# A change to a kernel

A Trainium2 kernel in raw Bass. Each change is traced through the code before it is run; then its result is given, and at the end why.

## The inputs

From the reference program:

~~~python
kernel_name = 'mk_decoder_postln_d1_seqx_r4_ea8e71'
~~~

The reference program's inputs, by name, type and shape:

~~~text
x: float32 [32, 256, 256]
ctx_1024: float32 [32, 256, 256]
mask_Bx1x1xS2_ik0: int32 [32, 1, 1, 256]
L0_attn_wq: float32 [256, 256]
L0_attn_wk: float32 [256, 256]
L0_attn_wv: float32 [256, 256]
L0_xattn_Wq: float32 [256, 256]
L0_xattn_bq: float32 [256]
L0_xattn_Wk: float32 [256, 256]
L0_xattn_bk: float32 [256]
L0_xattn_Wv: float32 [256, 256]
L0_xattn_bv: float32 [256]
L0_xattn_Wo: float32 [256, 256]
L0_xattn_bo: float32 [256]
L0_ffn_router_w: float32 [256, 8]
L0_ffn_router_b: float32 [8]
L0_ffn_w1: float32 [8, 256, 1024]
L0_ffn_b1: float32 [8, 1024]
L0_ffn_w2: float32 [8, 1024, 256]
L0_ffn_b2: float32 [8, 256]
~~~

## The kernel

This version passes the check below. Parts that the changes do not touch are left out, as marked.

~~~python
import functools
from contextlib import ExitStack
import numpy as np
import concourse.bass as bass
from concourse import mybir
F32 = mybir.dt.float32
BF16 = mybir.dt.bfloat16
U32 = mybir.dt.uint32
I32 = mybir.dt.int32
ALU = mybir.AluOpType
ACT = mybir.ActivationFunctionType
AX = mybir.AxisListType
P = 128
D = 256
H = 16
R = D // H
S = 256
T2 = S // P
KD = D // P
STRIP = 32
MASK_ROW, MAX_ROW = R, R + 1
SCORE_ROWS, SHIFT_ROWS = R + 1, R + 2
# ... lines 23 to 25 left out
HG = 4
GROUPS_OF_4 = H // HG
DUOS = H // 2
S_BANKS, W_BANKS = 2, 4
SELF, CROSS = 0, 1
Q, K = 0, 1
# ... lines 32 to 35 left out
TOKENS = 32 * S
CAP = -(-32 * S * 5 // (E * 4))
ROWS = E * CAP
SKIP = 4 * ROWS
CT = 5
# ... lines 41 to 47 left out
ROW = D + 2
# ... lines 49 to 52 left out
        self.sem, self.per = sem, per
    def count(self, b, k=None):
        return b * self.per + (self.per if k is None else k)
# ... lines 56 to 58 left out
class Drams:
    def __init__(self):
        self.slots = self.sums = self.image = None
    def make(self, nc):
        self.slots = nc.dram_tensor("slot_rows_dram", (ROWS, ROW), F32).ap()
        self.sums = nc.dram_tensor("sums_dram", (TOKENS + SPARE * P, D), F32).ap()
        self.image = nc.dram_tensor("stack_image_dram", (P, GROUPS_OF_4, 2, S), F32).ap()
DRAMS = Drams()
# ... lines 67 to 78 left out
def attend(nc, first_weights, x_rows, x_cols, ctx_cols, mask_cols, w_self, w_cross, biases, tables, router, x2_out,
           slots, logits, NB):
    ctx = ExitStack()
    DRAMS.make(nc)
    with ctx:
        def sb(name, shape, dt=F32):
            return ctx.enter_context(nc.sbuf_tensor(name, shape, dt))
        def steps(name, per):
            return Steps(ctx.enter_context(nc.semaphore(name)), per)
        def both(name, per_self, per_cross=None):
            return [steps(name + "_self", per_self), steps(name + "_cross", per_cross or per_self)]
        wqk = [sb(f"wqk{t}", [P, KD, 2 * D]) for t in (SELF, CROSS)]
        wv = [sb(f"wv{t}", [P, KD, D]) for t in (SELF, CROSS)]
        wo = sb("wo", [P, KD, D])
        rw = sb("rw", [P, KD, 8])
        rb = sb("rb", [P, 8])
        bias_qk = sb("bias_qk", [P, 2 * D])
        bias_v = sb("bias_v", [P, D])
        bias_o = sb("bias_o", [P, D])
        turn_weights = sb("turn_weights", [P, KD, 2, 2, P])
# ... lines 99 to 105 stand in the diff
        hidden_f = sb("hidden_f", [P, 32 * T2])
        mask_all = sb("mask_all", [P, 32, T2, 2])
        mask_now = sb("mask_now", [P, T2, 2])
        src = [sb("xT", [P, KD, S]), sb("ctxT", [P, KD, S])]
        x_res = sb("x_res", [P, T2, D])
        qk = sb("qk", [P, 2, 2, S])
        rot = sb("rot", [P, 2, 2, S])
        turned = sb("turned", [P, 2, 2, S])
        keys = sb("keys", [P, T2, D])
        padded = sb("padded", [P, T2, 2, H, STRIP])
        stack = [sb(f"stack{t}", [P, 2, GROUPS_OF_4, S]) for t in (SELF, CROSS)]
        val = [sb(f"val{t}", [P, T2, H, 32]) for t in (SELF, CROSS)]
        smax = [sb(f"smax{t}", [P, T2 * H]) for t in (SELF, CROSS)]
        nrows = [[sb(f"nrows{t}{half}", [H, P]) for half in range(2)] for t in (SELF, CROSS)]
        prob = sb("prob", [P, H, 2 * S])
        outT = [sb(f"outT{t}", [P, 4, S]) for t in (SELF, CROSS)]
        rden = sb("rden", [P, T2, H])
# ... lines 123 to 131 left out
        x1T = sb("x1T", [P, KD, S])
        att2 = sb("att2", [P, T2, D])
        attT = sb("attT", [P, KD, S])
# ... lines 135 to 137 left out
        x2T = sb("x2T", [P, KD, S])
# ... lines 139 to 147 left out
        gate = sb("gate", [P, TOP, T2])
        pick = sb("pick", [P, TOP, T2, E])
        chosen = sb("chosen", [P, T2, E], BF16)
        base = sb("base", [P, TOP, T2])
        carry = sb("carry", [P, E])
        pos = sb("pos", [P, T2, E])
        at_pos = sb("at_pos", [P, TOP, T2, E])
        own = sb("own", [P, TOP, T2])
        slot_f = sb("slot_f", [P, TOP, T2])
        beyond = sb("beyond", [P, TOP, T2])
        slot_u = sb("slot_u", [P, TOP, T2], U32)
        token = sb("token", [P, T2])
        expert = sb("expert", [P, E])
        count_i = sb("count_i", [P, SPARE], I32)
        token_i = sb("token_i", [P, T2], I32)
        expert_i = sb("expert_i", [P, E], I32)
        upto_f = sb("upto_f", [P, P])
# ... lines 165 to 170 stand in the diff
        load_first = steps("load_first", 4 * 16)
        load_w = steps("load_w", 12 * 16)
        src_in = both("src_in", 16)
        res_in = steps("res_in", 16)
# ... lines 175 to 181 stand in the diff
        rope_made = steps("rope_made", 1)
        written = [steps("written_" + part, 2 * 16) for part in "qk"]
        stack_in = [steps("stack_in_" + half, 2 * 16) for half in "01"]
        filled = steps("filled", 7)
        masks = steps("masks", 4)
        zeroed = steps("zeroed", 2)
        tables_made = steps("tables_made", 6)
        top = steps("top", 5)
        grew = steps("grew", 1)
        shared = steps("shared", 2)
        chose = steps("chose", 4)
        count_mm = steps("count_mm", 1)
        count_ev = steps("count_ev", 2)
        slotted = steps("slotted", 8)
        owned = steps("owned", 1)
        rows_sent = steps("rows_sent", TOP)
        gone = steps("gone", 16 * TOP * T2)
# ... lines 199 to 204 left out
        turned_made = steps("turned_made", 2)
        pad = steps("pad", 5)
        tr_mm = steps("tr_mm", 4)
        tr_ev = steps("tr_ev", 4)
# ... lines 209 to 221 left out
        proj_mm = steps("proj_mm", 1)
        x1b_made = steps("x1b_made", 1)
        x2T_mm = steps("x2T_mm", 1)
        x2T_ev = steps("x2T_ev", 1)
        r_mm = steps("r_mm", 1)
        r_ev = steps("r_ev", 1)
        fences = {e: ctx.enter_context(nc.semaphore("fence_" + e)) for e in ("pool", "dve")}
        def slots_of(emit, eng):
            def step(i):
                emit(i, SELF, CROSS, i, i - 2)
                emit(i, CROSS, SELF, i - 1, i)
            for i in range(NB + 3):
                step(i)
        def there(b):
            return not isinstance(b, int) or 0 <= b < NB
        def score_tile(X, bX, Y, bY, m):
            return ps_e if m % 2 == 1 and not there(bY) else ps_s
        def shift_tile(X, bX, Y, bY, m):
            return ps_s if m % 2 == 1 and not there(bX) else ps_e
        def before(T, b):
            other = b - 2 if T == SELF else b + 1
            return min(other, NB - 1) if isinstance(other, int) else other
        def by_head(a, t):
            return a[:, t, :].rearrange("p (m r) -> p m r", r=R)
        def max_columns(X, p):
# ... lines 247 to 253 stand in the diff
                ("out_rows", CROSS, 1, -2), ("stack_q", CROSS, 1, -1), ("project", SELF, 1, 1), ("pv", SELF, 0, 0),
                ("max_rows", CROSS, 0, -1), ("count", CROSS, 0, -3), ("values", CROSS, 0, -1), ("columns", CROSS, 0, -2),
                ("project_out", CROSS, 0, -2)]
        bank_of = {use[:3]: n % W_BANKS for n, use in enumerate(uses)}
        def bank(name, T, k=0):
            return bank_of[name, T, k]
        def work(name, T, k=0):
            return ps_w[:, bank(name, T, k), :]
        def reader(name, T, b, k=0):
            return {
                "pv": (pv_ev[T], b, k + 1), "out_rows": (ln[T], b, 2 + 2 * k), "values": (v_ev[T], b, 1),
                "columns": (col_ev[T], b, 1), "project_out": (ln[CROSS], b, 5), "x2_columns": (x2T_ev, b, 1),
                "route": (r_ev, b, 1), "count": (count_ev, b, 2),
                "project": (qk_ev[T], b, (k + 1) * qk_ev[T].per // T2), "max_rows": (neg_ev[T], b, k + 1),
                "stack_k": (tr_ev, b, 2 * k + 1), "stack_q": (tr_ev, b, 2 * k + 2),
            }[name]
        block = ctx.enter_context(nc.Block())
        def load_src(sp, T, b):
            cols = (x_cols, ctx_cols)[T]
            if isinstance(b, int) and b == 0:
                a = cols[0:1]
            else:
                a = cols[bass.ds(b, 1)]
            sp.dma_start(src[T][:, :, :], a.rearrange("b (k p) s -> p (b k) s", p=P)).then_inc(src_in[T].sem, 16)
        def write_part(eng, b, part):
            eng.wait_ge(turned_made.sem, turned_made.count(b, part + 1))
            if part == 0:
# ... lines 281 to 294 stand in the diff
                eng.dma_start(stack[SELF][:, part, 2 * half:2 * half + 2, :],
                              DRAMS.image[:, 2 * half:2 * half + 2, part, :]).then_inc(stack_in[half].sem, 16)
        def load_res(sp, b):
            a = x_rows[0:1] if isinstance(b, int) and b == 0 else x_rows[bass.ds(b, 1)]
            sp.dma_start(x_res[:, :, :], a.rearrange("b (t p) d -> p (b t) d", p=P)).then_inc(res_in.sem, 16)
        @block.sync
        def _(sp):
            def weight(dst, a):
                sp.dma_start(dst, a).then_inc(load_w.sem, 16)
            def by_k(a):
                return a.rearrange("(k p) n -> p k n", p=P)
            load_src(sp, SELF, 0)
            for dst, a in ((wqk[SELF][:, :, :], by_k(w_self["qk"])),
                           (rope_rows[:, 0, :, :], tables["cos"].rearrange("(t p) r -> p t r", p=P)),
                           (rope_rows[:, 1, :, :], tables["sin"].rearrange("(t p) r -> p t r", p=P)),
                           (ident[:, :], tables["ident"])):
                sp.dma_start(dst, a).then_inc(load_first.sem, 16)
            weight(wv[SELF][:, :, :], by_k(w_self["v"]))
            weight(mask_i[:, :], mask_cols)
            weight(wqk[CROSS][:, :, D:2 * D], by_k(w_cross["k"]))
# ... lines 315 to 318 left out
            weight(wqk[CROSS][:, :, 0:D], by_k(w_cross["q"]))
# ... lines 320 to 325 left out
            def store_x2(b):
# ... lines 327 to 329 left out
                sp.dma_start(DRAMS.sums[bass.ds(b * S, S), :].rearrange("(t p) d -> p t d", p=P),
                             x2[:, :, :]).then_inc(x2_sent.sem, 16)
            def place_maxima(T, b, half):
# ... lines 333 to 335 left out
                for j in range(HG):
                    row = STRIP * j + MAX_ROW
                    sp.dma_start(stack[T][row:row + 1, Q, 2 * half:2 * half + 2, :],
                                 nrows[T][half][4 * j:4 * j + 4, :]).then_inc(max_in[T].sem, 16)
            first_weights_from = 6
            def emit(i, X, Y, bX, bY):
                if there(bY):
                    place_maxima(Y, bY, 1)
                if X == SELF:
                    if there(i) and there(i + 1):
                        sp.wait_ge(v_mm[SELF].sem, v_mm[SELF].count(i))
                        load_src(sp, SELF, i + 1)
                    if there(i - 3):
                        store_x2(i - 3)
                    if there(i - 1) and there(i):
                        if ln[SELF].due(i - 1, 6):
                            sp.wait_ge(ln[SELF].sem, ln[SELF].count(i - 1, 6))
                        load_res(sp, i)
                    if there(i):
                        place_maxima(SELF, i, 0)
                else:
# ... lines 357 to 366 stand in the diff
                        load_src(sp, CROSS, bX + 1)
                n = i - first_weights_from
                if X == SELF and 0 <= n < len(first_weights):
                    first_weights[n](sp)
            slots_of(emit, sp)
            sp.wait_ge(x2_sent.sem, x2_sent.count(NB - 1))
            sp.wait_ge(slots_zero, (E + 1) * 16)
        @block.tensor
        def _(pe):
            pe.wait_ge(spin_made, 1)
            def keep_warm(n):
                for _ in range(n):
                    nc.tensor.matmul(ps_s[:, 0, :, :].rearrange("p t s -> p (t s)"), spin[:, 0:P], spin[:, :],
                                     start=True, stop=True)
            keep_warm(12)
            pe.wait_ge(load_first.sem, load_first.count(0))
# ... lines 383 to 392 left out
            def values(X, b, t):
# ... lines 394 to 396 left out
                if t == 0:
                    pe.wait_ge(src_in[X].sem, src_in[X].count(b))
                    take_bank("values", X, b)
                for k in range(KD):
                    mm = nc.tensor.matmul(work("values", X)[:, t * D:(t + 1) * D], src[X][:, k, t * P:(t + 1) * P],
                                          wv[X][:, k, :], start=(k == 0), stop=(k == KD - 1))
                if t == T2 - 1:
                    mm.then_inc(v_mm[X].sem, 1)
            def project(Y, b, n):
                half, piece = divmod(n, 2)
                if piece == 0:
                    take_bank("project", Y, b, half)
                if n == 0:
                    pe.wait_ge(src_in[Y].sem, src_in[Y].count(b))
                out = work("project", Y, half)
                if Y == SELF:
                    if b == 0 and piece == 0:
                        pe.wait_ge(weights_turned[half].sem, weights_turned[half].count(0))
                else:
                    part, left = ((K, src[CROSS]), (Q, x1T))[half]
                    if n == 2:
                        pe.wait_ge(col_ev[SELF].sem, col_ev[SELF].count(b))
                for k in range(KD):
                    if Y == SELF:
                        mm = nc.tensor.matmul(out[:, piece * S:(piece + 1) * S], turn_weights[:, k, half, piece, :],
                                              src[SELF][:, k, :], start=(k == 0), stop=(k == KD - 1))
                    else:
                        mm = nc.tensor.matmul(out[:, piece * D:(piece + 1) * D], left[:, k, piece * P:(piece + 1) * P],
                                              wqk[CROSS][:, k, part * D:(part + 1) * D],
                                              start=(k == 0), stop=(k == KD - 1))
                if piece == 1:
                    mm.then_inc(qk_mm[Y].sem, 1)
            def make_stack(name, Y, b, half):
                part = K if name == "stack_k" else Q
                if part == Q:
# ... lines 432 to 435 left out
                for gg in range(2):
                    g = 2 * half + gg
                    for t in range(T2):
                        mm = nc.tensor.transpose(work(name, Y, half)[:, gg * S + t * P:gg * S + (t + 1) * P],
                                                 padded[:, t, part, HG * g:HG * g + HG, :]
                                                 .rearrange("p h r -> p (h r)"), ident[:, :])
                mm.then_inc(tr_mm.sem, 1)
            def strip(h, rows):
                return slice(STRIP * (h % HG), STRIP * (h % HG) + rows)
# ... lines 445 to 450 left out
            def duo(X, bX, Y, bY, m):
# ... lines 452 to 464 left out
                for t in range(T2):
                    if there(bX):
                        for p in (2 * m, 2 * m + 1):
                            rows = strip(p, SCORE_ROWS)
                            mm = nc.tensor.matmul(scores[:, p % 2, t, :],
                                                  stack[X][rows, Q, p // HG, t * P:(t + 1) * P],
                                                  stack[X][rows, K, p // HG, :], start=True, stop=True)
                        if t == T2 - 1:
                            mm.then_inc(s_mm[X].sem, 1)
                    if there(bY):
                        for p in (2 * m, 2 * m + 1):
                            h = shifted_head(p)
                            rows = strip(h, SHIFT_ROWS)
                            mm = nc.tensor.matmul(shifted[:, p % 2, t, :],
                                                  stack[Y][rows, K, h // HG, t * P:(t + 1) * P],
                                                  stack[Y][rows, Q, h // HG, :], start=True, stop=True)
                        if t == T2 - 1:
                            mm.then_inc(e_mm[Y].sem, 1)
            def with_values(Y, b, half):
# ... lines 484 to 486 left out
                take_bank("pv", Y, b, half)
                for gg in range(2):
                    for t in range(T2):
                        for j in range(HG):
                            h = HG * (2 * half + gg) + j
                            mm = nc.tensor.matmul(work("pv", Y, half)[32 * j:32 * j + 32, gg * S:(gg + 1) * S],
                                                  val[Y][:, t, h, :], prob[:, h, t * S:(t + 1) * S],
# ... lines 494 to 501 left out
            def columns(X, b):
                pe.wait_ge(ln[X].sem, ln[X].count(b, 12 if X == SELF else 4))
                take_bank("columns", X, b)
                rows = x1 if X == SELF else att2
                for k in range(KD):
                    for t in range(T2):
                        mm = nc.tensor.transpose(work("columns", X)[:, k * S + t * P:k * S + (t + 1) * P],
                                                 rows[:, t, k * P:(k + 1) * P], ident[:, :])
                mm.then_inc(col_mm[X].sem, 1)
            def project_out(b):
                pe.wait_ge(col_ev[CROSS].sem, col_ev[CROSS].count(b))
                take_bank("project_out", CROSS, b)
                for t in range(T2):
                    for k in range(KD):
                        mm = nc.tensor.matmul(work("project_out", CROSS)[:, t * D:(t + 1) * D],
                                              attT[:, k, t * P:(t + 1) * P], wo[:, k, :],
                                              start=(k == 0), stop=(k == KD - 1))
                mm.then_inc(proj_mm.sem, 1)
            def x2_columns(b):
                pe.wait_ge(ln[CROSS].sem, ln[CROSS].count(b))
                take_bank("x2_columns", CROSS, b)
                for k in range(KD):
                    for t in range(T2):
                        mm = nc.tensor.transpose(work("x2_columns", CROSS)[:, k * S + t * P:k * S + (t + 1) * P],
                                                 x2[:, t, k * P:(k + 1) * P], ident[:, :])
                mm.then_inc(x2T_mm.sem, 1)
            def route(b):
                pe.wait_ge(x2T_ev.sem, x2T_ev.count(b))
                take_bank("route", CROSS, b)
                for t in range(T2):
                    for k in range(KD):
                        mm = nc.tensor.matmul(work("route", CROSS)[:, t * 8:(t + 1) * 8], x2T[:, k, t * P:(t + 1) * P],
                                              rw[:, k, :], start=(k == 0), stop=(k == KD - 1))
                mm.then_inc(r_mm.sem, 1)
            def count(b):
                if b == 0:
                    pe.wait_ge(tables_made.sem, tables_made.count(0))
                pe.wait_ge(chose.sem, chose.count(b, 3))
                take_bank("count", CROSS, b)
                out = work("count", CROSS)
                nc.tensor.matmul(out[:, 0:E], upto[:, :], chosen[:, 0, :], start=True, stop=True)
                nc.tensor.matmul(out[:, E:2 * E], upto[:, :], chosen[:, 1, :], start=True, stop=False)
                nc.tensor.matmul(out[:, E:2 * E], ones_b[:, :], chosen[:, 0, :], start=False, stop=True)
                nc.tensor.matmul(out[:, 2 * E:3 * E], ones_b[:, :], chosen[:, 0, :], start=True, stop=False)
                nc.tensor.matmul(out[:, 2 * E:3 * E], ones_b[:, :], chosen[:, 1, :], start=False, stop=True)\
                  .then_inc(count_mm.sem, 1)
# ... lines 548 to 554 left out
                    duo(X, bX, Y, bY, m)
                    if X == SELF:
                        beside_self(i, m)
                    else:
                        beside_cross(i, m)
                    if (i, X, m) in spins:
                        pe.wait_ge(s_max[CROSS].sem, s_max[CROSS].count(last))
                        pe.wait_ge(e_exp[CROSS].sem, e_exp[CROSS].count(last))
                        keep_warm(spins[i, X, m])
            def beside_self(i, m):
                if m == 0 and there(i - 1):
                    with_values(SELF, i - 1, 1)
                if m == 1:
                    if there(i - 2):
                        max_rows(CROSS, i - 2, 1)
                    if there(i - 1):
                        out_rows(SELF, i - 1, 0)
# ... lines 572 to 585 stand in the diff
                    if there(i - 1):
                        columns(SELF, i - 1)
                if m == 5:
                    if there(i - 1):
                        project(CROSS, i - 1, 2)
                        project(CROSS, i - 1, 3)
                    if there(i):
                        max_rows(SELF, i, 0)
                if m == 6:
                    if there(i - 3):
                        route(i - 3)
                    if there(i - 1):
                        make_stack("stack_k", CROSS, i - 1, 0)
                if m == 7:
                    if there(i - 1):
                        make_stack("stack_q", CROSS, i - 1, 0)
                    if there(i + 1):
                        project(SELF, i + 1, 0)
            def beside_cross(i, m):
# ... lines 605 to 614 stand in the diff
                    if there(i - 2):
                        out_rows(CROSS, i - 2, 0)
                        out_rows(CROSS, i - 2, 1)
                    if there(i - 1):
                        make_stack("stack_q", CROSS, i - 1, 1)
                if m == 3 and there(i + 1):
                    project(SELF, i + 1, 2)
                    project(SELF, i + 1, 3)
                if m == 4 and there(i):
                    with_values(SELF, i, 0)
                if m == 5:
                    if there(i - 1):
                        max_rows(CROSS, i - 1, 0)
                    if there(i - 3):
                        count(i - 3)
                    if there(i - 1):
                        values(CROSS, i - 1, 0)
# ... lines 632 to 635 left out
                if m == 7 and there(i - 1):
                    values(CROSS, i - 1, 1)
# ... lines 638 to 643 left out
            project(SELF, 0, 0)
            project(SELF, 0, 1)
            widen_rope()
            project(SELF, 0, 2)
            project(SELF, 0, 3)
            slots_of(emit, pe)
        @block.scalar
        def _(act):
            def empty_rows(n):
                act.wait_ge(zeroed.sem, zeroed.count(0))
                if n < E:
                    act.dma_start(DRAMS.slots[n * SPARE * P:(n + 1) * SPARE * P, :]
                                  .rearrange("(k p) d -> p k d", p=P), fill[:, :, :]).then_inc(slots_zero, 16)
                else:
                    act.dma_start(DRAMS.sums[TOKENS:TOKENS + SPARE * P, :].rearrange("(k p) d -> p k d", p=P),
                                  fill[:, :, 0:D]).then_inc(slots_zero, 16)
            def stack_columns(name, Y, b, half):
                part = K if name == "stack_k" else Q
                act.wait_ge(tr_mm.sem, tr_mm.count(b, 2 * half + (1 if part == K else 2)))
                if part == K and e_mm[Y].due(b - 1, 4 * half + 4):
                    act.wait_ge(e_mm[Y].sem, e_mm[Y].count(b - 1, 4 * half + 4))
                nc.scalar.copy(stack[Y][:, part, 2 * half:2 * half + 2, :],
                               work(name, Y, half).rearrange("p (g s) -> p g s", g=2)).then_inc(tr_ev.sem, 1)
            def exponentials(Y, b, m, shifted):
# ... lines 668 to 675 left out
                nc.scalar.activation(prob[:, h:h + 2, :].rearrange("p h s -> p (h s)"),
                                     shifted[:, :, :, :].rearrange("p h t s -> p (h t s)"),
                                     ACT.Exp, scale=SCALE).then_inc(e_exp[Y].sem, 2)
            def out_columns(Y, b, half):
# ... lines 680 to 683 left out
                nc.scalar.copy(outT[Y][:, 2 * half:2 * half + 2, :],
                               work("pv", Y, half).rearrange("p (g s) -> p g s", g=2)).then_inc(pv_ev[Y].sem, 1)
            def max_rows(X, b, half):
# ... lines 687 to 689 left out
                nc.scalar.copy(nrows[X][half][:, :], work("max_rows", X, half)[0:H, 0:P]).then_inc(neg_ev[X].sem, 1)
            def columns(X, b):
# ... lines 692 to 698 left out
                nc.scalar.copy((x1T if X == SELF else attT)[:, :, :],
                               work("columns", X).rearrange("p (k s) -> p k s", k=KD)).then_inc(col_ev[X].sem, 1)
            def x2_columns(b):
# ... lines 702 to 704 left out
                nc.scalar.copy(x2T[:, :, :], work("x2_columns", CROSS).rearrange("p (k s) -> p k s", k=KD)).then_inc(x2T_ev.sem, 1)
            def gates(b):
                act.wait_ge(top.sem, top.count(b))
                if chose.due(b - 1):
                    act.wait_ge(chose.sem, chose.count(b - 1))
                nc.scalar.activation(grown[:, :, :], below[:, :, :], ACT.Exp).then_inc(grew.sem, 1)
            def rows_to_send(b):
# ... lines 712 to 714 left out
                for c in range(TOP):
                    nc.scalar.copy(send[:, b % 2, c, :, 0:D], x2[:, :, :]).then_inc(rows_sent.sem, 1)
            def emit(i, X, Y, bX, bY):
                for m in range(DUOS):
                    n = (2 * i + X - 1) * DUOS + m
                    if 0 <= n <= E:
                        empty_rows(n)
                    if there(bY):
                        exponentials(Y, bY, m, shift_tile(X, bX, Y, bY, m))
                    if m == 0 and there(bX - 1):
                        out_columns(X, bX - 1, 1)
                    elif m == DUOS // 2 and there(bY):
                        out_columns(Y, bY, 0)
                    if m == 1 and there(bY):
                        max_rows(Y, bY, 1)
                    if X == SELF:
                        beside_self(i, m)
# ... lines 732 to 738 stand in the diff
                if m == 5:
                    if there(i):
                        max_rows(SELF, i, 0)
                    if there(i - 3):
                        rows_to_send(i - 3)
                if m == 6 and there(i - 1):
                    stack_columns("stack_k", CROSS, i - 1, 0)
# ... lines 746 to 754 stand in the diff
                    stack_columns("stack_q", CROSS, i - 1, 1)
                if m == 5:
                    if there(i - 1):
# ... lines 758 to 780 stand in the diff
                read_half(act, 0, half)
            slots_of(emit, act)
        @block.vector
        def _(dve):
            nc.vector.memset(spin[:, :], 1.0).then_inc(spin_made, 1)
            def masks_of_all():
                dve.wait_ge(load_w.sem, load_w.count(0))
                nc.vector.tensor_copy(mask_f[:, :], mask_i[:, :]).then_inc(masks.sem, 1)
                dve.wait_ge(masks.sem, masks.count(0, 1))
                nc.vector.tensor_scalar(hidden_f[:, :], mask_f[:, :], 0.0, None, ALU.is_equal).then_inc(masks.sem, 1)
                dve.wait_ge(masks.sem, masks.count(0, 2))
# ... lines 792 to 811 stand in the diff
                    if neg_mm[X].due(b - 1, p // (H // 2) + 1):
                        dve.wait_ge(neg_mm[X].sem, neg_mm[X].count(b - 1, p // (H // 2) + 1))
                nc.vector.tensor_reduce(max_columns(X, p), scores[:, :, :, :], AX.X, ALU.max)\
                  .then_inc(s_max[X].sem, 2)
            def values(X, b):
                dve.wait_ge(v_mm[X].sem, v_mm[X].count(b))
                if pv_mm[X].due(b - 1):
                    dve.wait_ge(pv_mm[X].sem, pv_mm[X].count(b - 1))
                rows = work("values", X).rearrange("p (t h r) -> p t h r", t=T2, h=H)
                if X == SELF:
                    nc.vector.tensor_copy(val[X][:, :, :, 0:R], rows).then_inc(v_ev[X].sem, 1)
                else:
                    bias = bias_v[:, :].rearrange("p (h r) -> p h r", h=H).unsqueeze(1).to_broadcast([P, T2, H, R])
                    nc.vector.tensor_tensor(val[X][:, :, :, 0:R], rows, bias, ALU.add).then_inc(v_ev[X].sem, 1)
            def cross_part(b, half):
                part = (K, Q)[half]
                dve.wait_ge(qk_mm[CROSS].sem, qk_mm[CROSS].count(b, half + 1))
                rows = work("project", CROSS, half).rearrange("p (t h r) -> p t h r", t=T2, h=H)
                bias = bias_qk[:, part * D:(part + 1) * D].rearrange("p (h r) -> p h r", h=H).unsqueeze(1)\
                    .to_broadcast([P, T2, H, R])
                if part == K:
# ... lines 833 to 835 left out
                else:
                    if tr_mm.due(b - 1):
                        dve.wait_ge(tr_mm.sem, tr_mm.count(b - 1))
                    out = padded[:, :, Q, :, 0:R]
                nc.vector.tensor_tensor(out, rows, bias, ALU.add).then_inc(qk_ev[CROSS].sem, 1)
            def turn(b, part):
                dve.wait_ge(qk_mm[SELF].sem, qk_mm[SELF].count(b, part + 1))
                if turned_made.due(b - 1, part + 1):
                    dve.wait_ge(turned_made.sem, turned_made.count(b - 1, part + 1))
                pair = work("project", SELF, part).rearrange("p (c s) -> p c s", c=2)
                cos = rope[:, 0, :].unsqueeze(1).to_broadcast([P, 2, S])
                nc.vector.tensor_tensor(qk[:, part, :, :], pair, cos, ALU.mult).then_inc(qk_ev[SELF].sem, 1)
                nc.vector.scalar_tensor_tensor(rot[:, part, 0, :], pair[:, 1, :], -1.0, rope[:, 1, :], ALU.mult, ALU.mult)\
                  .then_inc(qk_ev[SELF].sem, 1)
                nc.vector.tensor_tensor(rot[:, part, 1, :], pair[:, 0, :], rope[:, 1, :], ALU.mult)\
                  .then_inc(qk_ev[SELF].sem, 1)
            def mean_and_variance(X, b, done, rows, st):
                s = ln[X]
                dve.wait_ge(s.sem, s.count(b, done))
                for t in range(T2):
                    nc.vector.bn_stats(st[:, t, :], rows[:, t, :]).then_inc(s.sem, 1)
# ... lines 857 to 860 left out
            def normalise(X, b, rows, out):
                s = ln[X]
                dve.wait_ge(ln_r[X].sem, ln_r[X].count(b))
                for t in range(T2):
                    nc.vector.tensor_scalar(out[:, t, :], rows[:, t, :], mv[X][:, t, 0:1], rstd[X][:, t:t + 1],
                                            ALU.subtract, ALU.mult).then_inc(s.sem, 1)
            def divide(X, b, t):
# ... lines 868 to 877 left out
                nc.vector.reciprocal(rden[:, t, :], heads[:, :, R]).then_inc(s.sem, 1)
                dve.wait_ge(s.sem, s.count(b, 2 * t + 1))
                nc.vector.tensor_tensor(dst[:, t, :].rearrange("p (h r) -> p h r", h=H), heads[:, :, 0:R],
                                        rden[:, t, :].unsqueeze(2).to_broadcast([P, H, R]), ALU.mult)\
# ... lines 882 to 972 left out
            def beside_self(i, m):
                if i == 0 and m == 2:
                    masks_of_all()
                    dve.wait_ge(filled.sem, filled.count(0))
                if m == 0 and there(i - 3):
                    second_normed(i - 3)
                if m == 1 and there(i - 1):
                    divide(SELF, i - 1, 0)
                    divide(SELF, i - 1, 1)
                    first_sum(i - 1)
                if m == 2 and there(i - 1):
                    mean_and_variance(SELF, i - 1, 6, y, stats)
                if m == 3:
                    if there(i - 1):
                        first_normed(i - 1)
                    if there(i):
                        values(SELF, i)
                if m == 4 and there(i - 1):
# ... lines 991 to 997 stand in the diff
                    shares(i - 3)
                    choose(i - 3)
                if m == 1 and there(i + 1):
                    turn(i + 1, Q)
                if m == 2 and there(i - 2):
                    divide(CROSS, i - 2, 0)
                    divide(CROSS, i - 2, 1)
                if m == 3 and there(i + 1):
                    turn(i + 1, K)
                if m == 5 and there(i - 3):
                    positions(i - 3)
                if m == 6 and there(i - 2):
                    second_sum(i - 2)
                if m == 7:
                    if there(i - 1):
                        values(CROSS, i - 1)
# ... lines 1014 to 1020 left out
            turn(0, Q)
            turn(0, K)
            slots_of(emit, dve)
        @block.gpsimd
        def _(pool):
            def ready():
                pool.sem_inc(fences["pool"])
            def turned_part(b, part):
                if b > 0:
                    pool.wait_ge(written[part].sem, written[part].count(b - 1))
                pool.wait_ge(qk_ev[SELF].sem, qk_ev[SELF].count(b, 3 * (part + 1)))
                ready()
                nc.gpsimd.tensor_tensor(turned[:, part, :, :], qk[:, part, :, :], rot[:, part, :, :], ALU.add)\
                  .then_inc(turned_made.sem, 1)
            def masked_keys(b):
# ... lines 1036 to 1043 left out
                for t in range(T2):
                    nc.gpsimd.tensor_copy(padded[:, t, K, :, MASK_ROW],
# ... lines 1046 to 1048 left out
                for t in range(T2):
                    nc.gpsimd.tensor_scalar(padded[:, t, K, :, 0:R], by_head(keys, t), mask_now[:, t, 0:1],
# ... lines 1051 to 1098 left out
            def place(b):
# ... lines 1100 to 1103 left out
                nc.gpsimd.tensor_scalar(token[:, :], token[:, :], float(S), None, ALU.add).then_inc(s.sem, 1)
# ... lines 1105 to 1115 left out
            def scatter(b):
# ... lines 1117 to 1120 left out
                for t in range(T2):
                    for c in range(TOP):
                        nc.gpsimd.indirect_dma_start(
                            out=DRAMS.slots[:, :],
# ... lines 1125 to 1127 left out
            def emit(i, X, Y, bX, bY):
# ... lines 1129 to 1133 left out
                else:
                    if there(i + 1):
                        turned_part(i + 1, Q)
                        turned_part(i + 1, K)
# ... lines 1138 to 1146 left out
            def other_constants():
# ... lines 1148 to 1151 left out
                for t in range(T2):
                    nc.gpsimd.memset(padded[:, t, Q, :, MASK_ROW], 1.0)
                    last = nc.gpsimd.memset(padded[:, t, K, :, MAX_ROW], -1.0)
# ... lines 1155 to 1160 left out
            turned_part(0, Q)
            turned_part(0, K)
# ... lines 1163 to 1170 left out
def in_pairs(eng, n, emit):
# ... lines 1172 to 1176 left out
    def count(self, q, parity):
        return q * (self.per // 2) + (self.per - parity * (self.per // 2))
# ... lines 1179 to 1182 left out
class ExpertWeights:
    def __init__(self, nc, ctx, ident_dram, w1, b1, w2, b2):
        def sb(name, shape):
            return ctx.enter_context(nc.sbuf_tensor(name, shape, F32))
        self.ident_dram, self.w1_dram, self.b1_dram, self.w2_dram, self.b2_dram = ident_dram, w1, b1, w2, b2
        self.ident = sb("m_ident", [P, P])
        self.w1 = sb("w1_sb", [P, 2, KD, F])
# ... lines 1190 to 1219 left out
def run_experts(nc, ctx, weights, out):
    per_expert = CAP // CHUNK
    def sb(name, shape, dt=F32):
        return ctx.enter_context(nc.sbuf_tensor(name, shape, dt))
# ... lines 1224 to 1227 left out
    rows = sb("m_rows", [P, 2, CT, ROW])
    token_of = sb("m_token", [P, 2, CT], U32)
    gate_of = sb("m_gate", [P, 2, CT])
    cols = sb("m_cols", [P, 2, KD, CHUNK])
# ... lines 1232 to 1266 left out
    def turns(eng, emit):
# ... lines 1268 to 1273 left out
    def _(sp):
        def load(q, e, u, pe_):
# ... lines 1276 to 1283 left out
            sp.dma_start(rows[:, u, :, :], DRAMS.slots[bass.ds(q * CHUNK, CHUNK), :].rearrange("(c p) d -> p c d", p=P))\
# ... lines 1285 to 1288 left out
        for q in range(GROUPS):
            sp.dma_start(out_tile[:, q, :, :], of_group(DRAMS.sums, q)).then_inc(come[q], 16)
# ... lines 1291 to 1295 left out
    def _(pool):
        def store(q, e, u, pe_):
# ... lines 1298 to 1300 left out
            for c in range(CT):
                pool.wait_ge(o_done.sem, o_done.count(q, c + 1))
                pool.sem_inc(fence)
                nc.gpsimd.indirect_dma_start(
                    out=DRAMS.sums[:, :],
# ... lines 1306 to 1326 left out
    def _(pe):
        pe.wait_ge(id_in, 16)
        def to_columns(q, u, c):
# ... lines 1330 to 1335 left out
            for k in range(KD):
                mm = nc.tensor.transpose(ps_t[:, c % 2, k * P:(k + 1) * P], rows[:, u, c, k * P:(k + 1) * P],
                                         ident[:, :])
            mm.then_inc(t_mm.sem, 1)
        def hidden(q, u, pe_, e):
# ... lines 1341 to 1343 left out
            for m in range(FT):
                for half in range(2):
# ... lines 1346 to 1351 left out
                    for k in range(KD):
                        mm = nc.tensor.matmul(ps_h[:, n % 4, 0:HALF], w1_sb[:, pe_, k, m * P:(m + 1) * P],
                                              cols[:, u, k, half * HALF:(half + 1) * HALF],
                                              start=(k == 0), stop=(k == KD - 1))
# ... lines 1356 to 1397 left out
    def _(dve):
        def columns(q, u):
            for c in range(CT):
# ... lines 1401 to 1404 left out
                nc.vector.tensor_copy(cols[:, u, :, c * P:(c + 1) * P],
                                      ps_t[:, c % 2, 0:D].rearrange("p (k s) -> p k s", k=KD)).then_inc(t_ev.sem, 1)
# ... lines 1407 to 1409 left out
            nc.vector.tensor_copy(token_of[:, u, :], rows[:, u, :, D]).then_inc(noted.sem, 1)
            nc.vector.tensor_copy(gate_of[:, u, :], rows[:, u, :, D + 1]).then_inc(noted.sem, 1)
# ... lines 1412 to 1434 left out
def rope_tables():
    inverse = (1.0 / 10000.0 ** (np.arange(0, R, 2, dtype=np.float32) / np.float32(R))).astype(np.float32)
    angle = np.outer(np.arange(S, dtype=np.float32), inverse).astype(np.float32)
    return np.cos(angle), np.sin(angle)
def program(nc, a, out):
    NB = 32
    x2_dram = nc.dram_tensor("x2_dram", (NB, S, D), F32).ap()
# ... lines 1442 to 1458 left out
def kernel(**inputs):
# ... lines 1460 to 1463 left out
    def halves(w):
        return w.reshape(H, R // 2, 2, D).transpose(0, 2, 1, 3).reshape(D, D)
# ... lines 1466 to 1500 left out
    out = nc.dram_tensor("out_0", (32, S, D), F32, kind="ExternalOutput").ap()
# ... lines 1502 to 1504 left out
~~~

## The check

Each version is built for the chip and then run in the instruction-level simulator with its race detector on. The run must end, and the outputs must be finite and agree with the reference within bounds. A version can fail by a data race, a semaphore race, a deadlock, NaN or inf, wrong values, a read of memory that it has not written, or a refusal by the build. The simulator fills memory that was never written with NaN and refuses most reads of bytes that still belong to an earlier tile.

## Change 1, to the kernel above

~~~diff
--- before.py
+++ after.py
@@ -99,7 +99,6 @@
         rope_rows = sb("rope_rows", [P, 2, T2, R // 2])
         rope_wide = sb("rope_wide", [P, 2, T2, P])
         rope = sb("rope", [P, 2, S])
-        minus_ones = sb("minus_ones", [HG, GROUPS_OF_4, S])
         ident = sb("ident", [P, P])
         mask_i = sb("mask_i", [P, 32 * T2], I32)
         mask_f = sb("mask_f", [P, 32 * T2])
@@ -165,6 +164,7 @@
         upto = sb("upto_b", [P, P], BF16)
         ones_b = sb("ones_b", [P, P], BF16)
         spin = sb("spin", [P, 512], BF16)
+        first_rows = prob[:, 0:GROUPS_OF_4 * 2, :].rearrange("p h s -> p (h s)")
         ps_s = ctx.enter_context(nc.psum_tensor("ps_s", [P, S_BANKS, T2, S], F32))
         ps_e = ctx.enter_context(nc.psum_tensor("ps_e", [P, 2, T2, S], F32))
         ps_w = ctx.enter_context(nc.psum_tensor("ps_w", [P, W_BANKS, 512], F32))
@@ -175,7 +175,7 @@
         max_in = both("max_in", 2 * 4 * 16)
         x2_sent = steps("x2_sent", 16)
         consts = steps("consts", 2)
-        image_made = steps("image_made", 2 * 16)
+        image_made = steps("image_made", 16)
         weights_turned = both("weights_turned", 4)
         rope_wide_made = steps("rope_wide_made", 2 * T2)
         rope_mm = steps("rope_mm", 1)
@@ -247,7 +247,7 @@
             g, j = divmod(p, HG)
             return smax[X][:, :].rearrange("p (f j g t) -> p f j g t", f=2, j=HG, g=2)[:, g // 2, j:j + 2, g % 2, :]
         uses = [("pv", SELF, 1, -1), ("max_rows", CROSS, 1, -2), ("out_rows", SELF, 0, -1), ("out_rows", SELF, 1, -1),
-                ("values", SELF, 0, 0), ("x2_columns", CROSS, 0, -3), ("project", CROSS, 0, -1), ("pv", CROSS, 0, -2),
+                ("values", SELF, 0, 0), ("project", CROSS, 0, -1), ("x2_columns", CROSS, 0, -3), ("pv", CROSS, 0, -2),
                 ("columns", SELF, 0, -1), ("project", CROSS, 1, -1), ("max_rows", SELF, 0, 0), ("route", CROSS, 0, -3),
                 ("stack_k", CROSS, 0, -1), ("stack_q", CROSS, 0, -1), ("project", SELF, 0, 1),
                 ("pv", CROSS, 1, -2), ("max_rows", SELF, 1, 0), ("stack_k", CROSS, 1, -1), ("out_rows", CROSS, 0, -2),
@@ -281,14 +281,14 @@
                 if b > 0:
                     for half in range(2):
                         eng.wait_ge(stack_in[half].sem, stack_in[half].count(b - 1))
-                else:
-                    eng.wait_ge(image_made.sem, image_made.count(0))
             rows = DRAMS.image.rearrange("(j r) t c s -> j (r t) c s", j=HG)
             for c in range(2):
                 eng.dma_start(rows[:, STRIP * c:STRIP * (c + 1), part, :], turned[:, part, c, :]).then_inc(written[part].sem, 16)
         def read_half(eng, b, half):
             for part in (Q, K):
                 eng.wait_ge(written[part].sem, written[part].count(b))
+            if b == 0:
+                eng.wait_ge(image_made.sem, image_made.count(0))
             if e_mm[SELF].due(b - 1, 4 * half + 4):
                 eng.wait_ge(e_mm[SELF].sem, e_mm[SELF].count(b - 1, 4 * half + 4))
             for part in (Q, K):
@@ -357,10 +357,10 @@
                     if there(i + 1):
                         write_part(sp, i + 1, Q)
                         write_part(sp, i + 1, K)
-                        read_half(sp, i + 1, 0)
                     if there(bX):
                         place_maxima(CROSS, bX, 0)
                     if there(i + 1):
+                        read_half(sp, i + 1, 0)
                         read_half(sp, i + 1, 1)
                     if there(bX) and there(bX + 1):
                         sp.wait_ge(v_mm[CROSS].sem, v_mm[CROSS].count(bX))
@@ -572,14 +572,14 @@
                         out_rows(SELF, i - 1, 1)
                     if there(i):
                         values(SELF, i, 0)
-                if m == 2:
+                if m == 2 and there(i - 1):
+                    project(CROSS, i - 1, 0)
+                    project(CROSS, i - 1, 1)
+                if m == 3:
                     if there(i):
                         values(SELF, i, 1)
                     if there(i - 3):
                         x2_columns(i - 3)
-                if m == 3 and there(i - 1):
-                    project(CROSS, i - 1, 0)
-                    project(CROSS, i - 1, 1)
                 if m == 4:
                     if there(i - 2):
                         with_values(CROSS, i - 2, 0)
@@ -605,10 +605,10 @@
                 if m == 0 and there(i - 2):
                     with_values(CROSS, i - 2, 1)
                 if m == 1:
+                    if there(i + 1):
+                        project(SELF, i + 1, 1)
                     if there(i):
                         max_rows(SELF, i, 1)
-                    if there(i + 1):
-                        project(SELF, i + 1, 1)
                     if there(i - 1):
                         make_stack("stack_k", CROSS, i - 1, 1)
                 if m == 2:
@@ -732,7 +732,7 @@
                     else:
                         beside_cross(i, m)
             def beside_self(i, m):
-                if m == 2 and there(i - 3):
+                if m == 3 and there(i - 3):
                     x2_columns(i - 3)
                 if m == 4 and there(i - 1):
                     columns(SELF, i - 1)
@@ -746,9 +746,9 @@
                 if m == 7:
                     if there(i - 1):
                         stack_columns("stack_q", CROSS, i - 1, 0)
-                    if there(i - 3):
-                        gates(i - 3)
             def beside_cross(i, m):
+                if m == 0 and there(i - 3):
+                    gates(i - 3)
                 if m == 1 and there(i - 1):
                     stack_columns("stack_k", CROSS, i - 1, 1)
                 if m == 2 and there(i - 1):
@@ -758,23 +758,9 @@
                         max_rows(CROSS, i - 1, 0)
                     if there(i - 2):
                         columns(CROSS, i - 2)
-            def make_image():
-                image = DRAMS.image.rearrange("(j r) t c s -> j r t c s", j=HG)
-                act.wait_ge(consts.sem, consts.count(0))
-                act.dma_start(image[:, R:STRIP, :, :, :].rearrange("j r t c s -> j (r t c s)"),
-                              stack[SELF][0:HG * R, :, :, :].rearrange("p c t s -> p (c t s)")).then_inc(image_made.sem, 16)
-                act.wait_ge(image_made.sem, image_made.count(0, 16))
-                act.dma_start(image[:, MAX_ROW, :, K, :], minus_ones[:, :, :]).then_inc(image_made.sem, 16)
-            def turn_columns(part):
-                for k in range(KD):
-                    for c in range(2):
-                        columns_of = wqk[SELF][:, k, part * D:(part + 1) * D]\
-                            .rearrange("p (t j c f) -> p c j f t", t=GROUPS_OF_4, j=HG, c=2)[:, c, :, :, :]
-                        nc.scalar.copy(turn_weights[:, k, part, c, :].rearrange("p (j f t) -> p j f t", j=HG, f=R // 2),
-                                       columns_of).then_inc(weights_turned[part].sem, 1)
-            make_image()
-            act.wait_ge(load_first.sem, load_first.count(0))
-            turn_columns(Q)
+            act.wait_ge(consts.sem, consts.count(0))
+            act.dma_start(DRAMS.image.rearrange("(j r) t c s -> j r (t c s)", j=HG)[:, MASK_ROW:MAX_ROW + 1, :]
+                          .rearrange("j r n -> j (r n)"), first_rows[0:HG, :]).then_inc(image_made.sem, 16)
             for part in (Q, K):
                 write_part(act, 0, part)
             for half in range(2):
@@ -792,20 +778,25 @@
                 by_tile = hidden_f[:, :].rearrange("p (b t) -> p b t", t=T2)
                 nc.vector.tensor_scalar(mask_all[:, :, :, 0], by_tile, -1.0, 1.0, ALU.mult, ALU.add).then_inc(masks.sem, 1)
                 nc.vector.tensor_scalar(mask_all[:, :, :, 1], by_tile, MASK_VALUE, None, ALU.mult).then_inc(masks.sem, 1)
-            nc.vector.memset(stack[SELF][0:HG * R, :, :, :], 0.0).then_inc(consts.sem, 1)
-            nc.vector.memset(minus_ones[:, :, :], -1.0).then_inc(consts.sem, 1)
+            rows = first_rows[0:HG, :].rearrange("p (r t c s) -> p r t c s", r=2, t=GROUPS_OF_4, c=2)
+            nc.vector.memset(first_rows[0:HG, :], 0.0).then_inc(consts.sem, 1)
+            dve.wait_ge(consts.sem, consts.count(0, 1))
+            nc.vector.memset(rows[:, 1, :, K, :], -1.0).then_inc(consts.sem, 1)
             dve.wait_ge(load_first.sem, load_first.count(0))
-            for k in range(KD):
-                for c in range(2):
-                    columns_of = wqk[SELF][:, k, K * D:(K + 1) * D]\
-                        .rearrange("p (t j c f) -> p c j f t", t=GROUPS_OF_4, j=HG, c=2)[:, c, :, :, :]
-                    nc.vector.tensor_copy(turn_weights[:, k, K, c, :].rearrange("p (j f t) -> p j f t", j=HG, f=R // 2),
-                                          columns_of).then_inc(weights_turned[K].sem, 1)
+            def turn_columns(part):
+                for k in range(KD):
+                    for c in range(2):
+                        columns_of = wqk[SELF][:, k, part * D:(part + 1) * D]\
+                            .rearrange("p (t j c f) -> p c j f t", t=GROUPS_OF_4, j=HG, c=2)[:, c, :, :, :]
+                        nc.vector.tensor_copy(turn_weights[:, k, part, c, :].rearrange("p (j f t) -> p j f t", j=HG, f=R // 2),
+                                              columns_of).then_inc(weights_turned[part].sem, 1)
+            turn_columns(Q)
             for of in range(2):
                 for t in range(T2):
                     nc.vector.tensor_copy(rope_wide[:, of, t, :].rearrange("p (j f t) -> p j f t", j=HG, f=R // 2),
                                           rope_rows[:, of, t, :].unsqueeze(1).unsqueeze(3)
                                           .to_broadcast([P, HG, R // 2, GROUPS_OF_4])).then_inc(rope_wide_made.sem, 1)
+            turn_columns(K)
             def maxima(X, b, p, scores):
                 dve.wait_ge(s_mm[X].sem, s_mm[X].count(b, p // 2 + 1))
                 if p % (H // 2) == 0:
@@ -991,7 +982,7 @@
                     cross_part(i - 1, 0)
                 if m == 5 and there(i - 1):
                     cross_part(i - 1, 1)
-                if m == 6 and there(i - 3):
+                if m == 7 and there(i - 3):
                     routing_logits(i - 3)
             def beside_cross(i, m):
                 if m == 0 and there(i - 3):
~~~

### Trace

1. The hunks in order.
 - `minus_ones` is dropped.
 - `first_rows` is a view of `prob[:, 0:8, :]`, 4096 floats per partition.
 - `image_made` goes from 32 to 16.
 - In `uses`, `("project", CROSS, 0, -1)` and `("x2_columns", CROSS, 0, -3)` swap. These are ps_w banks 1 and 2.
 - The `image_made` wait moves from `write_part` to `read_half` for b == 0.
 - On sync, `read_half(sp, i + 1, 0)` moves behind `place_maxima(CROSS, bX, 0)`.
 - On PE, self m=2 and m=3 work is exchanged, and `project(SELF, i + 1, 1)` goes ahead of `max_rows(SELF, i, 1)`.
 - On ACT, `x2_columns` goes to m=3 and `gates` to cross m=0. `make_image` becomes one DMA, and `turn_columns` leaves ACT.
 - On DVE, the constants become two memsets on `first_rows`. Both `turn_columns` run there, and `routing_logits` moves to m=7.

2. Aliasing of `first_rows`. Eight heads of 512 floats are 4096, and r=2, t=4, c=2, s=256 is 2*4*2*256 = 4096, so the shapes fit. DVE zeroes partitions 0..3 and increments `consts` to 1. It waits for 1, then writes -1.0 at r=1, part K, and increments to 2. ACT waits for `consts.count(0)` = 2 before its DMA. Could an exponential overwrite `prob` while that DMA reads? ACT runs `read_half(act, 0, half)` before `slots_of(emit, act)`, and there it waits `image_made.count(0)` = 16, the full increment of one DMA. The first write to `prob` follows on the same engine, so the aliasing closes.

3. Values in the image. The `j r (t c s)` view is [4, 32, 2048]. The slice 16:18 merges into 4 contiguous runs of 4096. Row 16 is zero for Q and K. Row 17 is zero for Q and -1 for K. These match the old contents of those two rows, and the row-17 Q values are replaced later in `stack` by `place_maxima`.

4. Moved `image_made` wait. `write_part` uses `"(j r) t c s -> j (r t) c s"` and writes indices 0..31 and 32..63, so r = 0..7 and 8..15. The new DMA writes r = 16 and 17, so no bytes overlap and the two writes need no order. `read_half` waits both `written` semaphores and `image_made` on block 0. Later blocks on sync wait `stack_in` of the previous block in `write_part`. For block 1 those increments come from DMAs ACT issued after it waited on `image_made`, so the order carries over to sync and the blocks after it.

5. Coverage of the image. Which rows does `read_half` fetch? Its source is `DRAMS.image[:, 2 * half:2 * half + 2, part, :]`, which is all 128 rows, r = 0..31 in each of four strips. Writers are now r = 0..15 (turned parts) and r = 16, 17 (`first_rows`). The removed DMA wrote `image[:, R:STRIP, ...]`, r = 16..31. Rows r = 18..31 now have no visible writer: 14 rows in each of 4 strips, 56 of 128. `image` is an internal `dram_tensor` created in `make`, and every other printed access is one of those just listed.

6. Do those bytes matter to arithmetic? `duo` reads `strip(p, SCORE_ROWS)`, 17 rows, and `strip(h, SHIFT_ROWS)`, 18 rows, so r stays within 0..17. The undefined rows therefore stay out of scores and shifted scores, and the final numbers would be unaffected. The DMA itself still reads them. It reads DRAM that nothing has written, filled with NaN, and carries it into `stack[SELF]` partitions 18..31 of each strip, on block 0 and on every block after it. The check lists a read of memory that the version has not written as a failure in itself. The old zero source, `stack[SELF][0:HG * R]`, is gone too.

7. Bank rotation. `uses` has 28 entries, a multiple of 4. Around the swap: values SELF bank 0, project CROSS 0 bank 1, x2_columns bank 2, pv CROSS 0 bank 3. PE order is now values t=0 at m=1, project CROSS at m=2, values t=1 and x2_columns at m=3, pv CROSS at m=4. This agrees with the list, since values takes its bank only at t == 0. The body of `take_bank` is left out. Predecessors by the list are max_rows CROSS 1 on bank 1 and out_rows SELF 0 on bank 2. Both readers finish without anything later on PE. In cross m=1, piece 1 of project SELF stays in the bank taken at self m=7, so its move is harmless.

8. Queue cycles. At self m=3 DVE waits for `v_mm`, which PE gives at its own m=3 after `duo`. PE's columns at m=4 then waits for `v_ev`. No cycle arises. `routing_logits` at DVE self m=7 precedes PE's pv CROSS 1 at cross m=0, which reuses the route bank. `gates` at ACT cross m=0 follows the out columns of the same slot, whose PE work does not need DVE's cross m=0 work. DVE's shares wait for `grew` would then be met.

9. Sync order. For step i, `place_maxima(CROSS, i-1, 0)` depends on PE and ACT at cross m=5. None of that needs `read_half` of block i+1, which feeds `stack[SELF]` for the next self slot. The two write different stacks, so neither a cycle nor an overlap appears.

10. Start-up. `weights_turned` per part is KD * 2 = 4, and `turn_columns` increments it four times. DVE does Q, rope_wide, then K, and PE asks for Q, then `widen_rope`, then K. DVE waits on no PE work between them. ACT loses its `load_first` wait along with the weight copies that needed it.

11. Weighing. The reordering, banks and aliasing close. What remains is step 5: the first `read_half` reads 56 DRAM rows without a writer, on every schedule. The uncertainty is whether the simulator objects to a DMA that only carries such bytes, because the matmuls never take them. By the check's own terms it is an unwritten read, so the forecast is a failure there.

Verdict before the run: it reads memory that it has not written, or goes out of bounds (chance of passing: 40 in 100).

### Result

The version produced NaN or inf.

~~~text
NonfiniteError: stack_image_dram has 28672 nan elements, 43.75%
~~~

## Trying a fix

Step 5 of the trace found it. The message's 28672 nan elements are its 56 rows times the 512 floats that one `read_half` DMA takes from each, out of 128 * 512 = 65536, or 43.75%. Rows 18 to 31 of each strip of `stack_image_dram` need a finite writer before `image_made` completes.

~~~diff
--- before.py
+++ after.py
@@ -176,5 +176,5 @@
         x2_sent = steps("x2_sent", 16)
         consts = steps("consts", 2)
-        image_made = steps("image_made", 16)
+        image_made = steps("image_made", (1 + HG) * 16)
         weights_turned = both("weights_turned", 4)
         rope_wide_made = steps("rope_wide_made", 2 * T2)
@@ -762,4 +762,7 @@
             act.dma_start(DRAMS.image.rearrange("(j r) t c s -> j r (t c s)", j=HG)[:, MASK_ROW:MAX_ROW + 1, :]
                           .rearrange("j r n -> j (r n)"), first_rows[0:HG, :]).then_inc(image_made.sem, 16)
+            for j in range(HG):
+                act.dma_start(DRAMS.image[STRIP * j + MAX_ROW + 1:STRIP * (j + 1), :, :, :].rearrange("r t c s -> r (t c s)"),
+                              first_rows[0:STRIP - MAX_ROW - 1, 0:GROUPS_OF_4 * 2 * S]).then_inc(image_made.sem, 16)
             for part in (Q, K):
                 write_part(act, 0, part)
@@ -780,5 +783,5 @@
                 nc.vector.tensor_scalar(mask_all[:, :, :, 1], by_tile, MASK_VALUE, None, ALU.mult).then_inc(masks.sem, 1)
             rows = first_rows[0:HG, :].rearrange("p (r t c s) -> p r t c s", r=2, t=GROUPS_OF_4, c=2)
-            nc.vector.memset(first_rows[0:HG, :], 0.0).then_inc(consts.sem, 1)
+            nc.vector.memset(first_rows[0:STRIP - MAX_ROW - 1, :], 0.0).then_inc(consts.sem, 1)
             dve.wait_ge(consts.sem, consts.count(0, 1))
             nc.vector.memset(rows[:, 1, :, K, :], -1.0).then_inc(consts.sem, 1)
~~~

Four DMAs write zeros to rows 18 to 31 of the strips, from 14 zeroed partitions and the half of `first_rows` that never holds -1. All destinations are disjoint, and `read_half` waits for the full count of 5 * 16 = 80 before any read or any exponential overwrites `prob`. No new memory is taken. The remaining risk is a fault in the moved bank or queue order that the NaN hid; the trace found none. Chance of passing: 87 in 100.

The patched version passed the check.

The run confirms that the 14 unwritten rows per strip were the only thing the check refused; the patched version was not run on a chip. The patch cures the unwritten read: every row that `read_half` copies now has a writer. It gives up the single start-up DMA, since ACT issues five, while `minus_ones` stays dropped. A `read_half` that copies rows 0 to 17 of each strip would be another place to mend (not run).

## Why change 1 failed

The rule comes from the message: a `dma_start` source read as floats and holding NaN is refused, whatever the matmuls read later. Before the change the DMA into `image[:, R:STRIP, ...]` protected these rows, because it covered everything that `write_part` leaves out.

A chip's results would not be harmed by this (not run): the bytes land in `stack[SELF]`, but the score matmuls read only `SCORE_ROWS` = 17 or `SHIFT_ROWS` = 18 rows of a strip. No other printed line reads the rest of a strip, so there only the checker objects.

The trace in hindsight. The forecast was right about the failure and its cause; it called the fault an unwritten read, while the simulator reported the same DMA source as NaN. Steps 5 and 6 decided it and hold. Step 11's doubt, whether a DMA that "only carries such bytes" is refused, is settled: it is. Step 7 rested partly on the left-out `take_bank`, and step 8's "would then be met" was a guess on the left-out body of `shares`. The failing run does not test those. The patched version keeps that reordering and passed.

To carry over. When a change narrows the initialisation of a DRAM image, compare the rows written with the rows each later DMA copies, not with the rows the matmuls use; this simulator refuses NaN in a `dma_start` source read as floats even where no arithmetic reads it.
